# A change to a kernel

A Trainium2 kernel in raw Bass. Each change is traced through the code before it is run; then its result is given, and at the end why.

## The inputs

The reference program's inputs, by name, type and shape:

~~~text
L0_attn_x: float32 [8, 512, 128]
L0_attn_Wq: float32 [128, 1024]
L0_attn_Wk: float32 [128, 1024]
L0_attn_Wv: float32 [128, 1024]
L0_attn_pre_proj: float32 [16, 16]
L0_attn_post_proj: float32 [16, 16]
L0_attn_mem_k: float32 [16, 16, 64]
L0_attn_mem_v: float32 [16, 16, 64]
L0_attn_Wo: float32 [1024, 128]
L0_attn_bo: float32 [128]
L0_ffn_W1: float32 [8, 128, 256]
L0_ffn_b1: float32 [8, 256]
L0_ffn_W3: float32 [8, 128, 256]
L0_ffn_b3: float32 [8, 256]
L0_ffn_W2: float32 [8, 256, 128]
L0_ffn_b2: float32 [8, 128]
L0_ffn_Wg: float32 [128, 8]
L0_ffn_bg: float32 [8]
L0_ffn_Wf: float32 [128, 128]
L0_ffn_bf: float32 [128]
L1_attn_norm_w: float32 [128]
L1_attn_norm_b: float32 [128]
L1_attn_qkv_w: float32 [384, 128]
L1_attn_qkv_b: float32 [384]
L1_attn_proj_w: float32 [128, 128]
L1_attn_proj_b: float32 [128]
L1_ffn_Wr: float32 [128, 8]
L1_ffn_W1: float32 [8, 128, 512]
L1_ffn_b1: float32 [8, 512]
L1_ffn_W2: float32 [8, 512, 128]
L1_ffn_b2: float32 [8, 128]
~~~

## The kernel

This version passes the check below. Parts that the changes do not touch are left out, as marked.

~~~python
import itertools
from contextlib import ExitStack
import numpy as np
import concourse.bass as bass
from concourse import mybir
F32 = mybir.dt.float32
F32R = mybir.dt.float32r
U32 = mybir.dt.uint32
BF16 = mybir.dt.bfloat16
ALU = mybir.AluOpType
ACT = mybir.ActivationFunctionType
AX = mybir.AxisListType
P = 128
B, T, C = 8, 512, 128
NT = T // P
H, DH, NM = 16, 64, 16
HC = H * DH // P
NIT = H // 2
# ... lines 19 to 30 left out
KEYS = NM + T
UNITS = 2 * NT
BLOCKS = B * NT
TILES0 = 2 * B * NT + E0
SLOTS0 = TILES0 * P
# ... lines 36 to 41 stand in the diff
assert C == P and NS * P == ROWS_E and E1 == B and TILES0 % NT == 0
class Signal:
    def __init__(self, sem, per_row, preset=0):
        self.sem, self.per_row, self.preset = sem, per_row, preset
    def at(self, b, n):
        return b * self.per_row + (n + self.preset)
def build(nc, x, Wq, Wk, Wv, pre, post, mem_k, mem_v, Wo, bo, W1, b1, W3, b3, W2, b2, Wg, bg, Wf, bf,
          norm_w, norm_b, qkv_w, qkv_b, proj_w, proj_b, Wr, V1, c1, V2, c2, out, x0_slots, y0_slots, x_slots, y_slots):
    with ExitStack() as ctx:
        def sb(name, shape, dt=F32):
            return ctx.enter_context(nc.sbuf_tensor(name, shape, dt))
# ... lines 53 to 56 left out
        sc = ps("sc", [P, 5, 512])
        tr = ps("tr", [P, 512])
# ... lines 59 to 62 left out
        g_all = sb("g_all", [P, NIT, 2, NM])
# ... lines 64 to 77 left out
        ident_h = sb("ident_h", [P, P], BF16)
        causal = sb("causal", [P, P], BF16)
        before = sb("before", [P, P], BF16)
# ... lines 81 to 93 left out
        fb = sb("fb", [P, 7168])
        b13_b = fb[:, 0:4096].rearrange("p (e n) -> p e n", e=E0)
        w2f = fb[:, 4096:6144].rearrange("p (e m c) -> p e m c", e=E0, m=2)
        b2f_b = fb[:, 6144:7168].rearrange("p (e c) -> p e c", e=E0)
        scaled = fb[:, 0:4096].rearrange("p (c k n) -> p c k n", c=HC, k=4)
        v2 = fb[:, 0:4096].rearrange("p (e m c) -> p e m c", e=E1, m=HM1)
        xg = [fb[:, 5120 + 384 * i:5504 + 384 * i].rearrange("p (s c) -> p s c", c=C) for i in range(2)]
        c2_b = fb[:, 4096:5120].rearrange("p (e c) -> p e c", e=E1)
# ... lines 102 to 122 left out
        p0_pick = sb("p0_pick", [P, B, PICKS])
        take0 = sb("take0", [P, B, PICKS], U32)
        tile_e = sb("tile_e", [1, TILES0], mybir.dt.int32)
        x_hl = sb("x_hl", [P, 2, T], F32R)
# ... lines 127 to 140 stand in the diff
        sg = sb("sg", [P, NT, C])
        xn1T = sb("xn1T", [P, T])
        lg1 = sb("lg1", [P, NT, E1])
# ... lines 144 to 150 left out
        at = sb("at", [P, 4, PICKS])
# ... lines 152 to 161 left out
        k_flat = k_hl[:, :, :, :].rearrange("p a k n -> p (a k n)")
# ... lines 163 to 169 left out
        cmp0 = [fb[:, 4096 + 1024 * i:4096 + 1024 * (i + 1)].rearrange("p (b i j) -> p b i j", i=E0, j=E0) for i in range(2)]
        chosen0 = sb("chosen0", [P, BLOCKS, E0], BF16)
        ids0 = fb[:, 6144:6656].rearrange("p (i b) -> p i b", b=2 * BLOCKS)
        pk0 = fb[:, 6656:6912].rearrange("p (b e) -> p b e", e=E0)
        pm0 = fb[:, 6912:7168].rearrange("p (b e) -> p b e", e=E0)
# ... lines 175 to 286 left out
        mem_kept = sig("mem_kept", NIT * UNITS, 4)
        g_ready = [sig("g0_ready", NIT), sig("g1_ready", NIT)]
# ... lines 289 to 291 left out
        sc_ready = sig("sc_ready", NIT * UNITS)
        top_done = sig("top_done", NIT * UNITS)
        nmax_ready = sig("nmax_ready", NIT * UNITS)
        exp_done = sig("exp_done", NIT * UNITS)
        kept_ready = sig("kept_ready", NIT * UNITS, 4)
        rden_ready = sig("rden_ready", NIT * UNITS)
        attn_ready = sig("attn_ready", NIT * UNITS, 4)
        tr_ready = sig("tr_ready", NIT * UNITS, 4)
        attnT_ready = sig("attnT_ready", NIT * UNITS, 1)
# ... lines 301 to 364 left out
        out_ready = sig0("out_ready")
        stored = sem("stored")
        block = ctx.enter_context(nc.Block())
# ... lines 368 to 383 stand in the diff
            if name == "values1" and it < 0:
                return 0
            if name == "values1":
# ... lines 387 to 390 left out
        def misc_left(b, it, name):
            return misc_free.sem, misc_free.at(b, entry(name, it))
# ... lines 393 to 398 left out
        def c_bank(i):
            return sa[:, :] if i % 2 == 0 else bank(4)
# ... lines 401 to 412 left out
        def _(sp):
# ... lines 414 to 422 left out
            for dst, src in ((wg[:, :], Wg), (bg_b[:, :], row(bg).partition_broadcast(P))):
                sp.dma_start(dst, src).then_inc(loaded_v, 16)
            for dst, src in ((pre_col, pre), (wqT, Wq), (wkT, Wk)):
                if dst is pre_col:
                    for half in range(2):
                        sp.dma_start(pre_col[half * DH:(half + 1) * DH], heads_by_half(src, half)).then_inc(loaded_m, 16)
                else:
                    sp.dma_start(dst, src).then_inc(loaded_m, 16)
            sp.dma_start(ht[:, 0, 0:HC * NM].rearrange("p (c m) -> p c m", c=HC), mem_k).then_inc(loaded_n, 16)
            for h in range(P // NM):
                sp.dma_start(pre_row[h * NM:(h + 1) * NM], pre.rearrange("(g h) k -> h g k", g=2)[h:h + 1].to_broadcast(
                    [NM, 2, H])).then_inc(loaded_n, 16)
# ... lines 435 to 447 left out
            for dst, src in small:
                sp.dma_start(dst, src).then_inc(loaded_s, 16)
# ... lines 450 to 527 left out
        def _(pool):
# ... lines 529 to 583 left out
            for d in range(DUOS0):
# ... lines 585 to 588 left out
                pool.tensor_tensor(hu0[d % 2].rearrange("p (j n) -> p j n", j=2), hb0[d % 2][:, :, 0:HID0],
                                   hb0[d % 2][:, :, HID0:2 * HID0], ALU.mult).then_inc(hu0_ready, 1)
# ... lines 591 to 595 left out
            def split(dst, src):
                n = next(casts)
                pool.tensor_copy(dst[0], src).then_inc(cast_done, 1)
                pool.wait_ge(cast_done, n)
                return pool.tensor_tensor(dst[1], src, dst[0], ALU.subtract)
            def split_m(it, k):
                split([mt_hl[:, it, k, w, :] for w in range(2)], mt_all[:, it, k, :]).then_inc(mt_split, 1)
            def split_v1(e):
                split([v1_hl(e, w) for w in range(2)], v1[e]).then_inc(v1_split.sem, 1)
            def next_g(it, k):
                pool.tensor_copy(k_hl[:, :, k, 0:NM], g_hl[:, it % NIT, k, :, :]).then_inc(g_ready[k].sem, 1)
# ... lines 607 to 619 left out
            def picks(b):
# ... lines 621 to 632 left out
                pool.tensor_tensor(as_picks(1), pick[:, :, :, :], each(pos[:, :, :]), ALU.mult)
                pool.tensor_tensor(picked[:, 2, :, :], pick[:, :, :, :].rearrange("p k t e -> p (k t) e"),
                                   e_base[:, :].unsqueeze(1).to_broadcast([P, PICKS, E1]), ALU.mult)
# ... lines 636 to 644 left out
                pool.tensor_scalar(at[:, 1, :], of_pick[:, 1, :], float(CAP) - 0.5, THROWN, ALU.is_ge, ALU.mult)
# ... lines 646 to 649 left out
                pool.tensor_tensor(p_pick[:, bass.ds(b - 1, 1), :].rearrange("p o n -> p (o n)"), of_pick[:, 0, :], at[:, 2, :], ALU.mult)
# ... lines 651 to 666 left out
            def root1(b):
                pool.wait_ge(var1_ready.sem, var1_ready.at(b - 1, 1))
                pool.tensor_tensor(rstd1[:, bass.ds(b - 1, 1), :].rearrange("p o n -> p (o n)"),
                                   veps1[:, bass.ds(b - 1, 1), :].rearrange("p o n -> p (o n)"),
# ... lines 671 to 689 stand in the diff
                    normalise(b, v + 1, v)
                def gather0(n):
                    pool.indirect_dma_start(
                        out=y0_pick[:, n // NT, n % NT, :], out_offset=None, in_=y0_slots,
                        in_offset=bass.IndirectOffsetOnAxis(ap=put0[:, n:n + 1], axis=0)).then_inc(y0_taken.sem, 16)
                routing = picks(b) if tail else None
                for it in range(NIT):
# ... lines 697 to 704 stand in the diff
                                pool.wait_ge(v_in, 16 * (2 * E1 + 1))
                            if e >= 4:
                                n = it * UNITS if it < NIT - 1 else it * UNITS + 5
                                pool.wait_ge(sc_ready.sem, sc_ready.at(b, n))
                            split_v1(e)
                        if u == 0:
                            pool.wait_ge(sc_ready.sem, sc_ready.at(b, it * UNITS))
                            pool.nop(nofuse=True)
                            next_g(it, 1)
                        if u == 4 and not (last and it == NIT - 1):
                            pool.wait_ge(sc_ready.sem, sc_ready.at(b, it * UNITS + 4))
                            pool.nop(nofuse=True)
                            next_g(it + 1, 0)
                        if it == 0 and u == 7:
                            if tail:
# ... lines 720 to 725 left out
                        if tail and it == 1 and u == 2:
                            root(b)
                        if tail and (it, u) == (3, 1):
                            root1(b)
                        if tail and (it, u) in ((5, 5), (5, 6), (5, 7), (6, 0), (6, 1)):
                            next(routing)
                        if tail and (it, u) in SCATTER_AT:
# ... lines 733 to 740 left out
            for _ in picks(B):
# ... lines 742 to 757 left out
        def _(act):
            def copied(dst, src, stage, scale=1.0):
                act.wait_ge(su_pe, stage)
                act.activation(dst, src, ACT.Copy, scale=scale).then_inc(su_act, 1)
            def folds(first, dst):
                with act.Fori(0, 2) as i:
                    for j in range(2):
                        act.wait_ge(chunk_read.sem, (2 * HC) * i + ((first + j + 2) * HC))
                        act.activation(dst[:, bass.ds(4 * i + 2 * j, 2), :, :].rearrange("p a k c -> p (a k c)"),
                                       bank(j), ACT.Copy).then_inc(fold_copied.sem, 1)
# ... lines 768 to 774 left out
            for r in range(B):
# ... lines 776 to 780 left out
                act.activation(xn0T[r % 2], (tr, sa)[r % 2][:, :], ACT.Copy).then_inc(xn0T_ready, 1)
            for i in range(2):
                half = slice(16 * i, 16 * i + 16)
                act.wait_ge(logit0_ready, i + 1)
                act.activation(pr0[:, half, :], lg0[:, half, :], ACT.Exp).then_inc(gexp0_done, 1)
# ... lines 786 to 803 left out
            for e in range(E0):
                act.activation(w13_hl[:, e, 0, :], raw13[:, e, :], ACT.Copy).then_inc(w13_high, 1)
            def high0(q):
# ... lines 807 to 809 left out
                act.activation(x0T_hl[q % 2][0], tr[:, :], ACT.Copy).then_inc(x0T_high, 1)
# ... lines 811 to 815 left out
            def turned0(d):
# ... lines 817 to 819 left out
                act.activation(hh0T[d % 2], sa[:, :], ACT.Copy).then_inc(hh0T_ready, 1)
            def y0_out(q):
# ... lines 822 to 824 left out
                act.activation(y0_sb[q % 2], mbs[q % 2], ACT.Copy).then_inc(y0_copied, 1)
# ... lines 826 to 835 left out
            def evacuate(b, it, name, dst):
                act.wait_ge(*misc_done(b, it, name))
                return act.activation(dst, mb[:, :], ACT.Copy)
            def x_turned(b):
                act.wait_ge(xnT_ps.sem, xnT_ps.at(b, 1))
                act.activation(xnT[:, :], tr[:, :], ACT.Copy).then_inc(xnT_ready.sem, 1)
            def x_highs(b):
                act.wait_ge(xnT_ready.sem, xnT_ready.at(b, 1))
                act.wait_ge(sc_ready.sem, sc_ready.at(b, 0))
                act.activation(x_hl[:, 0, :], xnT[:, :], ACT.Copy).then_inc(x_high.sem, 1)
# ... lines 846 to 860 stand in the diff
            def row_tail(b):
                mem_turned(b - 1, 1)
                yield
                act.wait_ge(s0_ready.sem, s0_ready.at(b - 1, 1))
                act.activation(y0_pick[:, 0, :, :].rearrange("p t c -> p (t c)"), sa[:, :], ACT.Copy).then_inc(sa_read.sem, 1)
                yield
                act.wait_ge(xn1T_ps.sem, xn1T_ps.at(b - 1, 1))
                act.activation(xn1T[:, :], tr[:, :], ACT.Copy).then_inc(xn1T_ready.sem, 1)
                yield
                act.wait_ge(logit_ps.sem, logit_ps.at(b - 1, 1))
                act.activation(lg1[:, :, :], tr[:, 0:NT * E1].rearrange("p (t e) -> p t e", t=NT), ACT.Copy
# ... lines 872 to 874 left out
                act.activation(pr1[:, :, :], lg1[:, :, :], ACT.Exp).then_inc(gexp_done.sem, 1)
                yield
                act.wait_ge(pos_ps.sem, pos_ps.at(b - 1, 1))
                act.activation(pos[:, :, :].rearrange("p t e -> p (t e)"), tr[:, 0:NT * E1], ACT.Copy
# ... lines 879 to 881 left out
            def row(b, tail, last=False):
                rest = row_tail(b) if tail else None
                if tail:
                    turned(b, -2, -3)
                keys(b, 0, 0)
                if tail:
                    turned(b, -1, -2)
                for it in range(NIT):
                    for u in range(UNITS):
                        v = it * UNITS + u
                        if it == 0 and u < 3:
                            if u == 0 and tail:
                                turned(b, 0, -1)
                        else:
                            turned(b, v - 2, v - 3)
# ... lines 897 to 908 stand in the diff
                            x_turned(b + 1)
                        if tail:
                            for _ in range(ACT_TAIL.get((it, u), 0)):
# ... lines 912 to 925 left out
            def high(n):
                act.wait_ge(xg_turned.sem, n + 1)
                act.activation(xT_hl[n % 2][0], tr[:, 0:HALF], ACT.Copy).then_inc(xT_ready.sem, 1)
            def relu(n, m):
# ... lines 930 to 932 left out
                act.activation(hid[n % 2][m], bank(m)[:, 0:HALF], ACT.Relu, bias=c1c[:, n % E1, m:m + 1]
                               ).then_inc(up_act.sem, 1)
            def evacuate_c(i):
                name, r = stage(i)
                if name == "turn":
                    act.wait_ge(hT_ps.sem, r + 1)
                    act.activation(hnT[r % 2], c_bank(i), ACT.Copy).then_inc(hT_ready.sem, 1)
                if name == "v":
                    act.wait_ge(v_ps.sem, r + 1)
                    act.activation(vT[r % 2], c_bank(i), ACT.Identity, bias=v_bias[:, 0:1]).then_inc(vT_ready.sem, 1)
                if name == "cw":
                    act.wait_ge(cmax_ready.sem, r + 1)
                    act.activation(cw[:, r % 2, :], c_bank(i)[:, 0:C], ACT.Exp, bias=cmax[:, r % 2:r % 2 + 1],
                                   scale=float(1.0 / np.sqrt(T))).then_inc(cexp_done.sem, 1)
                if name == "cwT":
                    act.wait_ge(cwT_ps.sem, r + 1)
                    act.activation(cwT[:, r % 2, :], c_bank(i)[:, 0:C], ACT.Copy).then_inc(cwT_ready.sem, 1)
                if name == "apply":
                    act.wait_ge(aT_ps.sem, r + 1)
                    act.activation(aT[r % 2], c_bank(i), ACT.Copy).then_inc(aT_ready.sem, 1)
# ... lines 953 to 957 left out
            def hnorm(r):
                if r >= 2:
                    act.wait_ge(hT_ps.sem, r - 1)
                for t in range(NT):
                    ins = act.activation(hn[r % 2][:, t, :], xn_all[:, r, t * C:(t + 1) * C], ACT.Identity,
                                         bias=nbias1[:, r, t:t + 1], scale=rstd1[:, r, t:t + 1])
# ... lines 964 to 979 left out
            for n in range(UNITS_E):
# ... lines 981 to 998 left out
                if n == 1:
                    next(rest)
                    act.wait_ge(xn1_ready.sem, xn1_ready.at(B - 1, 1))
                    act.activation(xn_all[:, B - 1, :], flat(xn1), ACT.Copy).then_inc(xn1_kept.sem, 16)
# ... lines 1003 to 1011 left out
        def _(dve):
            for s in (chunk_read, fold_copied):
                dve.memset(den[:, 0:1], 0.0).then_inc(s.sem, s.preset)
# ... lines 1015 to 1038 left out
            def top2(pr, lg, rank, red_, a, b_, ties, n, exps):
# ... lines 1040 to 1050 left out
                other = pr.unsqueeze(2).to_broadcast([P, n, E0, E0])
# ... lines 1052 to 1122 left out
            def scale_chunks(first, src, col):
                with dve.Fori(0, 2) as i:
                    for j in range(2):
                        for c in range(HC):
                            dve.wait_ge(chunk_read.sem, (2 * HC) * i + ((first + j) * HC + c + 1))
                            dve.nop(nofuse=True)
                            dve.tensor_tensor(scaled[:, c, :, :], src[:, c, :].unsqueeze(1).to_broadcast([P, 4, C]),
                                              col[:, c, bass.ds(8 * i + 4 * j, 4)].unsqueeze(2).to_broadcast([P, 4, C]),
                                              ALU.mult).then_inc(chunk_ready, 1)
# ... lines 1132 to 1148 left out
            dve.tensor_scalar(qkvT[:, :, :].rearrange("p a c -> p (a c)"), qkv_raw, norm_w_col, None, ALU.mult)
            dve.drain()
            for s in (mem_kept, kept_ready, attn_ready, tr_ready, attnT_ready, av_done):
                dve.memset(den[:, 0:1], 0.0).then_inc(s.sem, s.preset)
                dve.drain()
            dve.memset(den[:, 1:2], 0.0).then_inc(su_done, 1)
            def low0(q):
                dve.wait_ge(x0T_high, q + 1)
                dve.tensor_tensor(x0T_hl[q % 2][1], tr[:, :], x0T_hl[q % 2][0], ALU.subtract).then_inc(x0T_low, 1)
            def hidden0(d):
# ... lines 1159 to 1161 left out
                for j in range(2):
                    e = dve.value_load(tile_e[0:1, 2 * d + j:2 * d + j + 1], min_val=0, max_val=E0 - 1)
                    ins = dve.tensor_tensor(hb0[d % 2][:, j, :], bank(2 * (d % 2) + j),
                                            b13_b[:, bass.ds(e, 1), :].rearrange("p o n -> p (o n)"), ALU.add)
                ins.then_inc(hb0_ready, 1)
            def silu0(d):
                dve.wait_ge(th0_ready, d + 1)
                dve.scalar_tensor_tensor(out=hh0[d % 2], in0=hh0[d % 2], scalar=1.0, in1=hu0[d % 2],
                                         op0=ALU.add, op1=ALU.mult).then_inc(hh0_ready, 1)
# ... lines 1171 to 1180 left out
            def x_lows(b):
                dve.wait_ge(x_high.sem, x_high.at(b, 1))
                dve.tensor_tensor(x_hl[:, 1, :], xnT[:, :], x_hl[:, 0, :], ALU.subtract).then_inc(x_low.sem, 1)
            def keys_low(b, it, k):
                dve.wait_ge(key_high.sem, key_high.at(b, 2 * it + k + 1))
                dve.nop(nofuse=True)
# ... lines 1187 to 1210 stand in the diff
                    dve.scalar_tensor_tensor(out=facc[:, t, :], in0=y0_pick[:, 0, t, :], scalar=p0_pick[:, bass.ds(b, 1), t],
                                             in1=bf_b[:, :], op0=ALU.mult, op1=ALU.add)
                yield
                dve.drain()
                for t in range(NT):
                    ins = dve.scalar_tensor_tensor(out=facc[:, t, :], in0=y0_pick[:, 1, t, :],
                                                   scalar=p0_pick[:, bass.ds(b, 1), NT + t],
                                                   in1=facc[:, t, :], op0=ALU.mult, op1=ALU.add)
# ... lines 1219 to 1221 left out
                dve.scalar_tensor_tensor(out=sg[:, :, :], in0=sg[:, :, :], scalar=1.0, in1=facc[:, :, :], op0=ALU.add, op1=ALU.mult)
                yield
            GATE_AT = ((5, 2), (5, 6), (6, 4))
            def row_tail(b):
# ... lines 1226 to 1228 left out
                dve.scalar_tensor_tensor(out=sg[:, :, :], in0=sg[:, :, :], scalar=0.5, in1=y0_pick[:, 0, :, :],
                                         op0=ALU.mult, op1=ALU.mult).then_inc(s0_used.sem, 1)
# ... lines 1231 to 1273 left out
                dve.reciprocal(red[:, 0:NT], red[:, 0:NT])
                yield
                dve.drain()
                dve.tensor_tensor(pr1[:, :, :], pr1[:, :, :], red[:, 0:NT].unsqueeze(2).to_broadcast([P, NT, E1]), ALU.mult)
                yield
                dve.drain()
                other = pr1[:, :, :].unsqueeze(2).to_broadcast([P, NT, E1, E1])
                own = pr1[:, :, :].unsqueeze(3).to_broadcast([P, NT, E1, E1])
                dve.tensor_tensor(cmpa[:, :, :, :], other, own, ALU.is_gt)
                dve.tensor_tensor(cmpb[:, :, :, :], other, own, ALU.is_equal)
                yield
                dve.drain()
                dve.tensor_tensor(cmpb[:, :, :, :], cmpb[:, :, :, :],
                                  ties1[:, :, :].unsqueeze(1).to_broadcast([P, NT, E1, E1]), ALU.mult)
# ... lines 1288 to 1301 left out
            def row(b, tail, last=False):
                rest = row_tail(b) if tail else None
                gating = row_gate(b)
                if tail:
                    keep(b, 0, -1)
                keys_low(b, 0, 0)
                for it in range(NIT):
                    for u in range(UNITS):
                        v = it * UNITS + u
# ... lines 1311 to 1319 stand in the diff
                        if (it, u) in GATE_AT:
                            next(gating)
                        if tail:
                            for _ in range(DVE_TAIL.get((it, u), 0)):
                                next(rest)
            dve.wait_ge(x1_in, 16)
# ... lines 1326 to 1330 left out
            keep(B, 0, -1)
            def low(n):
                dve.wait_ge(xT_ready.sem, n + 1)
                dve.tensor_tensor(xT_hl[n % 2][1], tr[:, 0:HALF], xT_hl[n % 2][0], ALU.subtract).then_inc(xT_low.sem, 1)
            def relu(n, m):
# ... lines 1336 to 1338 left out
                dve.tensor_scalar(hid[n % 2][m], bank(m)[:, 0:HALF], c1c[:, n % E1, m:m + 1], 0.0, ALU.add, ALU.max
# ... lines 1340 to 1350 left out
            def weights(r):
# ... lines 1352 to 1354 left out
                dve.reciprocal(csum[:, r % 2:r % 2 + 1], csum[:, r % 2:r % 2 + 1])
                dve.drain()
                dve.tensor_scalar(cw[:, r % 2, :], cw[:, r % 2, :], csum[:, r % 2:r % 2 + 1], None, ALU.mult
# ... lines 1358 to 1377 left out
            def evacuate_c(i):
# ... lines 1379 to 1394 left out
                if name == "cw":
# ... lines 1396 to 1398 left out
                    dve.tensor_scalar(cmax[:, r % 2:r % 2 + 1], cmax[:, r % 2:r % 2 + 1], float(-1.0 / np.sqrt(T)), None,
                                      ALU.mult).then_inc(cmax_ready.sem, 1)
# ... lines 1401 to 1407 left out
            for n in range(UNITS_E):
# ... lines 1409 to 1435 left out
                if n == E1 - 1:
                    dve.wait_ge(rstd1_ready.sem, rstd1_ready.at(B, 0))
                    dve.scalar_tensor_tensor(out=nbias1[:, :, :], in0=mv1[:, :, :, 0], scalar=-1.0, in1=rstd1[:, :, :],
                                             op0=ALU.mult, op1=ALU.mult).then_inc(nbias1_ready, 1)
# ... lines 1440 to 1445 left out
        def _(pe):
# ... lines 1447 to 1461 left out
            for r in range(B + 1):
                if r < B:
# ... lines 1464 to 1466 left out
                    turn((tr, sa)[r % 2], xn_all[:, r, :]).then_inc(xn0T_ps, 1)
# ... lines 1468 to 1478 left out
            for t in range(BLOCKS):
                n = BLOCKS - t
                ins = pe.matmul(bank(2)[:, (t + 1) * E0:(BLOCKS + 1) * E0], ones_h[:, :],
                                chosen0[:, t:t + 1, :].to_broadcast([P, n, E0]), start=False, stop=(t == BLOCKS - 1),
                                skip_group_check=True)
# ... lines 1484 to 1520 left out
            pe.matmul(bank(2)[:, 2 * C:2 * C + 1], qkv_raw[:, 2 * C:3 * C], norm_b_col, start=True, stop=True).then_inc(su_pe, 1)
# ... lines 1522 to 1524 left out
            def turned0(q):
# ... lines 1526 to 1528 left out
                turn(tr, xg0[q % 2].rearrange("p s c -> p (s c)")).then_inc(xg0_turned, 1)
            tile_of = {}
            def up0(d):
# ... lines 1532 to 1535 left out
                for j in range(2):
# ... lines 1537 to 1539 left out
                    for n, (w, x_) in enumerate(PARTS):
                        ins = pe.matmul(bank(2 * (d % 2) + j), x0T_hl[q % 2][x_][:, (i % NT) * P:(i % NT + 1) * P],
# ... lines 1542 to 1564 left out
            for d in range(DUOS0 + 3):
                if d < DUOS0:
                    up0(d)
                if d % 2 == 0 and d // 2 + 1 < GROUPS0:
                    turned0(d // 2 + 1)
                if 2 <= d < DUOS0 + 2:
                    hh_turned0(d - 2)
# ... lines 1572 to 1608 stand in the diff
                ins.then_inc(av_done.sem, 1)
            def misc(b, it, name, guard, pieces):
                pe.wait_ge(*guard)
                for at, width, lhsT, rhs, start, stop in pieces:
                    ins = pe.matmul(mb[:, at:at + width], lhsT, rhs, start=start, stop=stop)
                ins.then_inc(misc_ready.sem, 1)
                return misc_left(b, it, name)
            def keys(b, it, k, guard, first):
                if first:
                    pe.wait_ge(mt_split, 2 * it + k + 1)
                return misc(b, it, f"keys{k}", guard, [(0, T, mt_hl[:, it, k, w, :], x_hl[:, m, :], i == 0, i == 2)
                                                       for i, (w, m) in enumerate(PARTS)])
            def values(b, it, k, guard):
                return misc(b, it, f"values{k}", guard, [(t * C, C, xnT[:, t * P:(t + 1) * P], n_all[:, it, k, :], True, True)
                                                         for t in range(NT)])
            def x_turned(b, guard):
                if guard is not None:
                    pe.wait_ge(*guard)
                pe.wait_ge(xn_loaded.sem, xn_loaded.at(b, 16))
                pe.nop(nofuse=True)
                turn(tr, flat(xn)).then_inc(xnT_ps.sem, 1)
                return xnT_ready.sem, xnT_ready.at(b, 1)
            def mem_turned(b, g, guard):
                pe.wait_ge(*guard)
                pe.wait_ge(mem_kept.sem, mem_kept.at(b, NIT * UNITS * (g + 1) // 2))
                for t in range(NT):
                    ins = pe.transpose(tr[:, t * P:(t + 1) * P],
# ... lines 1636 to 1638 left out
            def mem_attend(b, g):
                pe.wait_ge(memT_ready.sem, memT_ready.at(b, g + 1))
                for t in range(NT):
                    ins = pe.matmul(sa[:, t * C:(t + 1) * C], memT[:, t * P:(t + 1) * P], r_all[:, g, :],
                                    start=False, stop=(g == 1), skip_group_check=True)
                return ins
            def xn1_turned(b, guard):
                pe.wait_ge(*guard)
                pe.wait_ge(xn1_ready.sem, xn1_ready.at(b - 1, 1))
                pe.nop(nofuse=True)
                turn(tr, flat(xn1)).then_inc(xn1T_ps.sem, 1)
                return xn1T_ready.sem, xn1T_ready.at(b - 1, 1)
            def logits(b, guard):
                pe.wait_ge(*guard)
                pe.wait_ge(xn1T_ready.sem, xn1T_ready.at(b - 1, 1))
                for t in range(NT):
                    ins = pe.matmul(tr[:, t * E1:(t + 1) * E1], xn1T[:, t * P:(t + 1) * P], wr[:, :], start=True, stop=True)
                ins.then_inc(logit_ps.sem, 1)
                return lg1_read.sem, lg1_read.at(b - 1, 1)
            def positions(b, guard):
                pe.wait_ge(*guard)
                pe.wait_ge(chosen_ready.sem, chosen_ready.at(b - 1, 1))
                for t in range(NT):
                    for s in range(t + 1):
                        ins = pe.matmul(tr[:, t * E1:(t + 1) * E1], before[:, :] if s == t else ones_h[:, :],
# ... lines 1664 to 1666 left out
            def row(b, tail, last=False):
                guard = (misc_free.sem, misc_free.at(b, 0)) if tail else (xnT_ready.sem, xnT_ready.at(b, 1))
                tr_left = None
                if tail:
# ... lines 1671 to 1673 left out
                guard = keys(b, 0, 0, guard, not tail)
                if tail:
                    turned(b, -1, -2)
                    attend(b, -2, -3)
                for it in range(NIT):
# ... lines 1679 to 1688 stand in the diff
                                    turned(b, 0, -1)
                                    attend(b, -1, -2)
                                if u == 1:
# ... lines 1692 to 1694 left out
                        else:
                            turned(b, v - 2, v - 3, tr_left)
                            tr_left = None
                            if v == 4:
                                if tail:
                                    pe.wait_ge(sa_read.sem, sa_read.at(b - 1, 1))
                                    pe.nop(nofuse=True)
                                pe.matmul(sa[:, :], ones_row[:, :], bo_row[:, :, :].to_broadcast([1, NT, C]),
# ... lines 1703 to 1712 stand in the diff
                        if tail and v == 1:
                            tr_left = mem_turned(b - 1, 1, (attnT_ready.sem, attnT_ready.at(b, 0)))
                        if it == 4 and u == 2:
                            tr_left = mem_turned(b, 0, turned_by)
                        if tail and (it, u) == (2, 2):
                            tr_left = xn1_turned(b, turned_by)
                        if tail and (it, u) == (3, 2):
                            tr_left = logits(b, turned_by)
                        if tail and (it, u) == (5, 2):
# ... lines 1722 to 1735 left out
            guard = mem_turned(B - 1, 1, (attnT_ready.sem, attnT_ready.at(B, 0)))
            def turned_in(n, guard=None):
                pe.wait_ge(xg_loaded[n % 2], 32 * (n // 2 + 1))
                pe.wait_ge(*(guard or (xT_low.sem, n)))
                for s in range(3):
                    w = P if s < 2 else HALF - 2 * P
                    ins = pe.transpose(tr[:, s * P:s * P + w], xg[n % 2][0:w, s, :], ident[0:w, 0:w])
                ins.then_inc(xg_turned.sem, 1)
            def up(n, m):
# ... lines 1745 to 1748 left out
                for i, (w, x_) in enumerate(PARTS):
# ... lines 1750 to 1805 left out
            pe.wait_ge(*misc_left(B - 1, NIT - 1, "values1"))
            turned_in(0, guard)
            mem_attend(B - 1, 1).then_inc(s0_ready.sem, 1)
            for n in range(UNITS_E):
# ... lines 1810 to 1812 left out
                if n == 2:
                    guard = logits(B, guard)
# ... lines 1815 to 1820 left out
                if n == 3:
                    guard = positions(B, (xT_low.sem, n + 2))
# ... lines 1823 to 1834 left out
                if n == 1:
                    guard = xn1_turned(B, (xT_low.sem, n + 2))
# ... lines 1837 to 1875 left out
~~~

## The check

Each version is built for the chip and then run in the instruction-level simulator with its race detector on. The run must end, and the outputs must be finite and agree with the reference within bounds. A version can fail by a data race, a semaphore race, a deadlock, NaN or inf, wrong values, a read of memory that it has not written, or a refusal by the build. The simulator fills memory that was never written with NaN and refuses most reads of bytes that still belong to an earlier tile.

## Change 1, to the kernel above

~~~diff
--- before.py
+++ after.py
@@ -36,6 +36,7 @@
 GROUPS0 = TILES0 // NT
 DUOS0 = TILES0 // 2
 CUTS0 = B * T // P
+T_OF = (1, 3, 2, 0, 0, 3, 2, 1)
 KEEP_AT = (0, 144, 416, 816, 1344)
 TURN_AT = (0, 128, 384, 768, 1280)
 PARTS = ((0, 0), (0, 1), (1, 0))
@@ -127,14 +128,16 @@
         g_hl = sb("g_hl", [P, NIT, 2, 2, NM], F32R)
         k_hl = sb("k_hl", [P, 2, 2, KEYS], F32R)
         wv = sb("wv", [P, NT, 2, C])
-        top8 = sb("top8", [P, NT, 8])
-        nmax = sb("nmax", [P, NT])
-        den = sb("den", [P, NT])
-        rden = sb("rden", [P, NT])
+        top8 = sb("top8", [P, UNITS, 8])
+        nmax = sb("nmax", [P, UNITS])
+        den = sb("den", [P, UNITS])
+        rden = sb("rden", [P, UNITS])
         ex = sb("ex", [P, KEEP_AT[-1]])
         kept = sb("kept", [P, KEEP_AT[-1]])
         attn = sb("attn", [P, TURN_AT[-1]])
         attnT = sb("attnT", [P, TURN_AT[-1]])
+        ex2, kept2, attn2 = fb[:, 5888:6304], fb[:, 6304:6720], fb[:, 6720:7104]
+        attnT2 = sb("attnT2", [P, 3 * P])
         attn_mem = sb("attn_mem", [P, NT, H, NM])
         memT = sb("memT", [P, T])
         y0_pick = sb("y0_pick", [P, 2, NT, C])
@@ -368,16 +371,29 @@
         def bank(i):
             return sc[:, i, :]
         mbs = [mb[:, :], bank(4)]
-        def score_slot(u):
-            t = u % NT
+        def score_slot(b, u):
+            i = u % UNITS
+            t = T_OF[i]
             n = NM + P * (t + 1)
             if n > 512:
                 return sc[:, 0:2, :].rearrange("p a n -> p (a n)")[:, 512 - NM - 256:512 - NM - 256 + n], n
-            return bank(2 + t)[:, 0:n], n
-        def keep_slot(a, u):
-            return a[:, KEEP_AT[u % NT]:KEEP_AT[u % NT + 1]]
-        def turn_slot(a, u):
-            return a[:, TURN_AT[u % NT]:TURN_AT[u % NT + 1]]
+            turn_ = 5 * ((b * NIT * UNITS + u) // UNITS) + {0: 0, 2: 1, 3: 2, 4: 2, 6: 3, 7: 4}[i]
+            at = n if i == 4 else 0
+            return bank(2 + turn_ % 3)[:, at:at + n], n
+        def bank_of(b, u):
+            return bank(2 + (5 * ((b * NIT * UNITS + u) // UNITS) + 2) % 3)
+        def keep_slot(a, a2, u):
+            i = u % UNITS
+            t = T_OF[i]
+            if i in (4, 7):
+                return a2[:, 0:KEEP_AT[1]] if t == 0 else a2[:, KEEP_AT[1]:KEEP_AT[2]]
+            return a[:, KEEP_AT[t]:KEEP_AT[t + 1]]
+        def turn_slot(a, a2, u):
+            i = u % UNITS
+            t = T_OF[i]
+            if i in (4, 7):
+                return a2[:, 0:P] if t == 0 else a2[:, P:3 * P]
+            return a[:, TURN_AT[t]:TURN_AT[t + 1]]
         def entry(name, it):
             if name == "keys0":
                 return 4 * it + 1 if it == 0 else 4 * it
@@ -671,19 +687,20 @@
                                    neghalf[:, 0:NT], ALU.pow).then_inc(rstd1_ready.sem, 1)
             V1_AT = ((0, 6), (1, 5), (2, 1), (2, 7), (3, 6), (4, 6), (6, 7), (7, 7))
             def normalise(b, n, u):
-                t = u % NT
-                src, dst = keep_slot(kept, u), turn_slot(attn, u)
+                i = u % UNITS
+                t = T_OF[i]
+                src, dst = keep_slot(kept, kept2, u), turn_slot(attn, attn2, u)
                 it, head = divmod(u, UNITS)
                 pool.wait_ge(rden_ready.sem, rden_ready.at(b, n))
                 pool.wait_ge(tr_ready.sem, tr_ready.at(b, n - 4))
                 pool.nop(nofuse=True)
-                pool.tensor_scalar(dst, src[:, NM:NM + P * (t + 1)], rden[:, t:t + 1], 1.0, ALU.mult, ALU.mult
+                pool.tensor_scalar(dst, src[:, NM:NM + P * (t + 1)], rden[:, i:i + 1], 1.0, ALU.mult, ALU.mult
                                    ).then_inc(attn_ready.sem, 1)
                 if u == 0:
                     pool.wait_ge(memT_ps.sem, memT_ps.at(b, 0))
                     pool.nop(nofuse=True)
                 pool.tensor_scalar(attn_mem[:, t, 2 * (it % NIT) + head // NT, :], src[:, 0:NM],
-                                   rden[:, t:t + 1], 1.0, ALU.mult, ALU.mult).then_inc(mem_kept.sem, 1)
+                                   rden[:, i:i + 1], 1.0, ALU.mult, ALU.mult).then_inc(mem_kept.sem, 1)
             def row(b, tail, last=False):
                 def norm(it, u):
                     v = it * UNITS + u
@@ -697,8 +714,8 @@
                     for u in range(UNITS):
                         if it or u or tail:
                             norm(it, u - 1)
-                        if not tail and it + 1 < NIT and u in (2, 5):
-                            split_m(it + 1, int(u == 5))
+                        if not tail and it + 1 < NIT and u in (1, 4):
+                            split_m(it + 1, int(u == 4))
                         if last and (it, u) in V1_AT:
                             e = V1_AT.index((it, u))
                             if e == 0:
@@ -846,15 +863,15 @@
             def keys(b, it, k):
                 evacuate(b, it, f"keys{k}", k_hl[:, 0, k, NM:KEYS]).then_inc(key_high.sem, 1)
             def exps(b, n, u):
-                t = u % NT
-                src, w = score_slot(u)
+                i = u % UNITS
+                src, w = score_slot(b, u)
                 act.wait_ge(nmax_ready.sem, nmax_ready.at(b, n))
-                act.activation(keep_slot(ex, u), src, ACT.Exp, bias=nmax[:, t:t + 1]).then_inc(exp_done.sem, 1)
+                act.activation(keep_slot(ex, ex2, u), src, ACT.Exp, bias=nmax[:, i:i + 1]).then_inc(exp_done.sem, 1)
             def turned(b, n, u):
-                t = u % NT
+                t = T_OF[u % UNITS]
                 act.wait_ge(tr_ready.sem, tr_ready.at(b, n))
                 act.wait_ge(av_done.sem, av_done.at(b, n - 4))
-                act.activation(turn_slot(attnT, u), tr[:, 0:P * (t + 1)], ACT.Copy).then_inc(attnT_ready.sem, 1)
+                act.activation(turn_slot(attnT, attnT2, u), tr[:, 0:P * (t + 1)], ACT.Copy).then_inc(attnT_ready.sem, 1)
             def mem_turned(b, g):
                 act.wait_ge(memT_ps.sem, memT_ps.at(b, g + 1))
                 act.activation(memT[:, :], tr[:, :], ACT.Copy).then_inc(memT_ready.sem, 1)
@@ -897,12 +914,14 @@
                         if it == NIT - 1 and u == 7 and not last:
                             x_highs(b + 1)
                         exps(b, v + 1, v)
-                        if u == 0:
-                            keys(b, it, 1)
-                        if u == 4 and it + 1 < NIT:
+                        if v == 0:
+                            keys(b, 0, 1)
+                        if u == 7 and it + 1 < NIT:
+                            keys(b, it + 1, 1)
+                        if u == 3 and it + 1 < NIT:
                             keys(b, it + 1, 0)
-                        if u == 3 or (u == 7 and it + 1 < NIT) or (u == 4 and it == NIT - 1):
-                            k = int(u != 3)
+                        if u in (1, 5):
+                            k = int(u == 5)
                             act.wait_ge(av_done.sem, av_done.at(b, it * UNITS + (k - 1) * NT))
                             evacuate(b, it, f"values{k}", wv[:, :, k, :]).then_inc(misc_free.sem, 1)
                         if it == NIT - 1 and u == 5 and not last:
@@ -1187,24 +1206,24 @@
                 dve.tensor_tensor(k_hl[:, 1, k, NM:KEYS], mb[:, :], k_hl[:, 0, k, NM:KEYS], ALU.subtract
                                   ).then_inc(misc_free.sem, 1)
             def top(b, n, u):
-                t = u % NT
-                src, w = score_slot(u)
+                i = u % UNITS
+                src, w = score_slot(b, u)
                 dve.wait_ge(sc_ready.sem, sc_ready.at(b, n))
                 dve.nop(nofuse=True)
-                dve.max(top8[:, t, :], src).then_inc(top_done.sem, 1)
+                dve.max(top8[:, i, :], src).then_inc(top_done.sem, 1)
                 dve.wait_ge(top_done.sem, top_done.at(b, n))
-                dve.tensor_scalar(nmax[:, t:t + 1], top8[:, t, 0:1], -1.0, None, ALU.mult
+                dve.tensor_scalar(nmax[:, i:i + 1], top8[:, i, 0:1], -1.0, None, ALU.mult
                                   ).then_inc(nmax_ready.sem, 1)
             def keep(b, n, u):
-                t = u % NT
-                src, w = score_slot(u)
+                i = u % UNITS
+                src, w = score_slot(b, u)
                 dve.wait_ge(exp_done.sem, exp_done.at(b, n))
                 dve.wait_ge(mem_kept.sem, mem_kept.at(b, n - 4))
-                dve.scalar_tensor_tensor(out=keep_slot(kept, u), in0=src, scalar=top8[:, t, 7:8],
-                                         in1=keep_slot(ex, u), op0=ALU.is_ge, op1=ALU.mult,
-                                         accum_out=den[:, t:t + 1]).then_inc(kept_ready.sem, 1)
+                dve.scalar_tensor_tensor(out=keep_slot(kept, kept2, u), in0=src, scalar=top8[:, i, 7:8],
+                                         in1=keep_slot(ex, ex2, u), op0=ALU.is_ge, op1=ALU.mult,
+                                         accum_out=den[:, i:i + 1]).then_inc(kept_ready.sem, 1)
                 dve.wait_ge(kept_ready.sem, kept_ready.at(b, n))
-                dve.reciprocal(rden[:, t:t + 1], den[:, t:t + 1]).then_inc(rden_ready.sem, 1)
+                dve.reciprocal(rden[:, i:i + 1], den[:, i:i + 1]).then_inc(rden_ready.sem, 1)
             def row_gate(b):
                 dve.wait_ge(y0_taken.sem, y0_taken.at(b, 16 * PICKS))
                 for t in range(NT):
@@ -1311,9 +1330,11 @@
                         top(b, v + 1, v)
                         if it == NIT - 1 and u == 7 and not last:
                             x_lows(b + 1)
-                        if u == 1:
+                        if v == 1:
+                            keys_low(b, 0, 1)
+                        if u == 0 and it:
                             keys_low(b, it, 1)
-                        if u == 5 and it + 1 < NIT:
+                        if u == 4 and it + 1 < NIT:
                             keys_low(b, it + 1, 0)
                         if v:
                             keep(b, v, v - 1)
@@ -1572,37 +1593,52 @@
                 if d >= 3:
                     down0(d - 3)
             def scores(b, n, u):
-                t = u % NT
-                it, k = u // UNITS, u % UNITS // NT
-                dst, w = score_slot(u)
-                if u % NT == 0:
-                    pe.wait_ge(g_ready[k].sem, g_ready[k].at(b, it + 1))
-                    pe.wait_ge(*misc_left(b, it, f"keys{k}"))
+                i = u % UNITS
+                it, k = u // UNITS, i // NT
+                if i == 4:
+                    return
+                dst, w = score_slot(b, u)
+                for k_ in {0: (0,), 3: (1,)}.get(i, ()):
+                    pe.wait_ge(g_ready[k_].sem, g_ready[k_].at(b, it + 1))
+                    pe.wait_ge(*misc_left(b, it, f"keys{k_}"))
                 pe.wait_ge(kept_ready.sem, kept_ready.at(b, n - 4))
+                t = T_OF[i]
+                at = slice(t * P, (t + 1) * P)
+                if i == 3:
+                    other, _ = score_slot(b, u + 1)
+                    both = bank_of(b, u)[:, 0:2 * w].rearrange("p (k n) -> p k n", k=2)
+                    for j, (a, m) in enumerate(PARTS):
+                        pe.matmul(both, x_hl[:, a, at], k_hl[:, m, 0:2, 0:w], start=(j == 0), stop=False,
+                                  skip_group_check=True)
+                    pe.matmul(dst[:, w - P:w], ident_h[:, :], causal[:, :], start=False, stop=True,
+                              skip_group_check=True).then_inc(sc_ready.sem, 1)
+                    pe.matmul(other[:, w - P:w], ident_h[:, :], causal[:, :], start=False, stop=True,
+                              skip_group_check=True).then_inc(sc_ready.sem, 1)
+                    return
                 cut = w if w <= 512 else w - 256
                 for lo, hi in ((0, cut), (cut, w)):
                     if lo == hi:
                         continue
-                    for i, (a, m) in enumerate(PARTS):
-                        pe.matmul(dst[:, lo:hi], x_hl[:, a, t * P:(t + 1) * P], k_hl[:, m, k, lo:hi],
-                                  start=(i == 0), stop=(i == 2 and hi < w), skip_group_check=True)
+                    for j, (a, m) in enumerate(PARTS):
+                        pe.matmul(dst[:, lo:hi], x_hl[:, a, at], k_hl[:, m, k, lo:hi],
+                                  start=(j == 0), stop=(j == 2 and hi < w), skip_group_check=True)
                 pe.matmul(dst[:, w - P:w], ident_h[:, :], causal[:, :], start=False, stop=True,
                           skip_group_check=True).then_inc(sc_ready.sem, 1)
             def turned(b, n, u, tr_left=None):
-                t = u % NT
+                t = T_OF[u % UNITS]
                 pe.wait_ge(attn_ready.sem, attn_ready.at(b, n))
                 pe.wait_ge(*(tr_left or (attnT_ready.sem, attnT_ready.at(b, n - 1))))
-                src = turn_slot(attn, u)
+                src = turn_slot(attn, attn2, u)
                 for j in range(t + 1):
                     ins = pe.transpose(tr[:, j * P:(j + 1) * P], src[:, j * P:(j + 1) * P], ident[:, :])
                 ins.then_inc(tr_ready.sem, 1)
             def attend(b, n, u):
-                t = u % NT
+                t = T_OF[u % UNITS]
                 k = u % UNITS // NT
-                if t == 0:
+                if u % NT == 0:
                     pe.wait_ge(*misc_left(b, u // UNITS, f"values{k}"))
                 pe.wait_ge(attnT_ready.sem, attnT_ready.at(b, n))
-                src = turn_slot(attnT, u)
+                src = turn_slot(attnT, attnT2, u)
                 for j in range(t + 1):
                     ins = pe.matmul(sa[:, t * C:(t + 1) * C], src[:, j * P:(j + 1) * P], wv[:, j, k, :],
                                     start=False, stop=False, skip_group_check=True)
@@ -1679,10 +1715,6 @@
                     for u in range(UNITS):
                         v = it * UNITS + u
                         scores(b, v + 1, v)
-                        if u == 3:
-                            guard = values(b, it, 0, guard)
-                        if u == 7 and it + 1 < NIT:
-                            guard = values(b, it, 1, guard)
                         if it == 0 and u < 3:
                             if tail:
                                 if u == 0:
@@ -1703,10 +1735,14 @@
                                           start=True, stop=False, skip_group_check=True)
                             if v >= 4:
                                 attend(b, v - 3, v - 4)
-                        if u == 0:
-                            guard = keys(b, it, 1, guard, not tail)
-                        if u == 4:
-                            guard = keys(b, it + 1, 0, guard, not tail) if it + 1 < NIT else values(b, it, 1, guard)
+                        if v == 0:
+                            guard = keys(b, 0, 1, guard, not tail)
+                        if u == 7 and it + 1 < NIT:
+                            guard = keys(b, it + 1, 1, guard, not tail)
+                        if u == 3 and it + 1 < NIT:
+                            guard = keys(b, it + 1, 0, guard, not tail)
+                        if u in (1, 5):
+                            guard = values(b, it, int(u == 5), guard)
                         if it == 4 and u == 7:
                             mem_attend(b, 0)
                         turned_by = (attnT_ready.sem, attnT_ready.at(b, v - 2))
~~~

### Trace

1. The hunks in order.
   - Constants: `T_OF = (1,3,2,0,0,3,2,1)` sets a new tile order.
   - Buffers: `top8`, `nmax`, `den` and `rden` widen to UNITS. `ex2`, `kept2` and `attn2` are cut from `fb[5888:7104]`, and `attnT2` is new.
   - `score_slot`: PSUM banks 2..4 rotate by `turn_`, and units 3 and 4 share one bank.
   - Pool: `normalise` indices change, and `split_m` moves to u 1 and 4.
   - ACT: `exps` and `turned` use the new slots, and the evacuations move.
   - DVE: `top` and `keep` use the new slots, and `keys_low` moves.
   - PE: unit 3 computes units 3 and 4 together, and `keys` and `values` move.

2. Is each head covered? Units 0..3 give t = 1,3,2,0 and units 4..7 give 0,3,2,1. Each half is a permutation, so `attn_mem` and `sa[:, t*C:...]` get every tile once. Covered.

3. Do the extra buffers fit and stay apart? `ex2` is 5888:6304 (416) and serves 0:144 and 144:416. `kept2` is 6304:6720, the same. `attn2` is 6720:7104 (384) and serves 0:128 and 128:384. `attnT2` is 384 wide. `xg` ends at 5120+384+384 = 5888, and `v2` and `c2_b` end at 5120.
   - The range does overlap `w2f`, `b2f_b`, `ids0`, `pk0` and `pm0` of the first phase. The first `ex2` write needs `nmax_ready`, which DVE raises after `sc_ready` from PE, so the earlier DVE and PE work lies before it.
   - Other views of `fb` in the left-out lines cannot be judged.

4. Do the SBUF slots keep four units of distance? t=3 uses units 1, 5, 9, and t=2 uses 2, 6, 10. Main t=1 uses 0 and 8, main t=0 uses 3 and 11, and the second set uses 4, 12 and 7, 15. The smallest distance is 4. `keep` waits `mem_kept.at(b, n - 4)`, `normalise` waits `tr_ready` n-4, and ACT `turned` waits `av_done` n-4. All of these match.

5. Bank reuse by `scores`. Turns are u0:0, u2:1, u3/u4:2, u6:3, u7:4, u8:5, u10:6, u11:7. With mod 3, u6 follows u0, u7 follows u2, u8 follows u3/u4, u10 follows u6, and u11 (with u12) follows u7.
   - At v=8, n=9 and the wait is `kept_ready` 5, so units 0..4 are done.
   - At v=11 the wait is 8, so unit 7 is done.
   - Units 1 and 5 in banks 0 and 1 are 4 apart. Over a row there are 40 turns, and the formula carries b, so `keep(b, 0, -1)` gives turn 5*(8b-1)+4, the same bank as its writer. Reuse is ordered.

6. Does the misc chain keep its order? Old: keys0(0), keys1(0), values0(0), keys0(1), values1(0), keys1(1). New by u: pre, 0, 1, 3, 5, 7, which is the same order. The last iteration gives values0 at 1 and values1 at 5. `entry` therefore still matches. ACT runs keys1(0) at v=0, values0 at u1, keys0(1) at u3, values1 at u5 and keys1(1) at u7. DVE lows come at v=1, u=4 and u=8.
   - Deadlock check: PE values0 at v=1 needs the DVE low of keys1(0), which comes after `top` of unit 1, already scored. PE keys1(1) at v=7 needs ACT values1 at u5, which waits `av_done` it*8, met from `it` 1 on by the attend at PE u3. PE values0(1) at v=9 needs the DVE low at v=8. PE `attend` of unit 4 at v=8 needs values1, evacuated at ACT u5. No cycle appears.
   - `split_m` k=0 at Pool u1 precedes PE keys0 at u3, and k=1 at u4 precedes keys1 at u7.

7. Are the key buffers safe? The unit-3 matmul reads `k_hl[:, m, 0:2, 0:w]`, w=144, for both heads. It waits `g_ready[1]` and `misc_left` of keys1. Head 0 is overwritten after PE keys0(it+1), issued at u3 behind the scores. The Trainium skill's TensorE page says matmuls complete in program order, so `misc_ready` covers those reads. Head 1 is overwritten after keys1 at u7, likewise. `next_g(it+1, 0)` waits `sc_ready` 4, raised after all three PARTS matmuls. In the last iteration ACT evacuates values1 before `x_turned(b + 1)`, so `xnT` has been read. Closed.

8. Is the joint output legal? It spans 2*144 = 288 fp32 columns, inside one 512-column bank. `start=True` on the first clears the whole bank once, and the causal matmuls use `start=False` and add. The values are right.

9. When may a reader enter that bank? Unit 3 ends in two matmuls. `dst[:, w - P:w]` (columns 16..143) carries `.then_inc(sc_ready.sem, 1)`, then `other[:, w - P:w]` (columns 160..287) carries a second increment. In row 0 these make `sc_ready` 4 and 5. DVE `top` for unit 3 has n=4: `dve.wait_ge(sc_ready.sem, sc_ready.at(b, n))` is met at 4, and then `dve.max(top8[:, i, :], src)` reads columns 0..143 of the same bank.
   - Does anything order that read behind the second causal matmul? The only wait is for 4, and the following waits on `top_done` concern DVE itself. The increment to 5 is not awaited until `top` of unit 4. PE is issuing the second matmul back to back. Nothing orders them.
   - The bytes differ, but the bank and all four quadrants are the same. The Trainium skill's PSUM page says two engines on one bank and quadrant collide even at disjoint columns, and that the guard must be by bank.

10. Is there a second pair in that bank? After `nmax_ready` 4, ACT `exps` of unit 3 reads columns 0..143. DVE goes on to `keep` of unit 2 and then `top` of unit 4, reading columns 144..287. That `top` waits `sc_ready` 5 only, not `exp_done` 4. The same PSUM page counts reads against reads too. The old `bank(2 + t)` gave consecutive units different banks, so these are new pairs.

11. A lesser question is `bank(2 + turn_ % 3)` when b is a runtime value, as `bass.ds(b - 1, 1)` hints. The loop over rows is left out, so this stays open.

12. Weighing. Slots, reuse distances, misc order and values hold. The PE write of unit 4's causal part against the DVE read of unit 3, in one bank with no wait between, is present in every iteration from the first. The ACT and DVE reads add a second pair. The forecast is a PSUM bank conflict, reported as a data race. The doubt is whether the detector judges by bank where the columns are disjoint.

Verdict before the run: it fails with a data race (chance of passing: 32 in 100).

### Result

The version failed with a data race.

~~~text
PsumBankConflict: PSUM bank conflict (core 0): DVE READ(sc) and the earlier PE WRITE(sc) both use PSUM bank 4, partitions 0-31, and nothing orders them: the earlier instruction is PE instruction #823 and engine DVE is only synchronized with PE instructions through #822.
Prior Instruction I-22228 :  PE Matmult out=[dt.float32@sc_set+2208:[[2560, 128], [1, 128]]] in=[dt.bfloat16@causal_set:[[128, 128], [1, 128]], dt.bfloat16@ident_h_set:[[128, 128], [1, 128]]] start_tensor_calc=False stop_tensor_calc=True tile_size=(128, 128) tile_position=(0, 0)  update:S[sc_ready]++1
Current Instruction I-12039 : DVE Max out=[dt.float32@top8_set+24:[[64, 128], [1, 8]]] in=[dt.float32@sc_set+2048:[[2560, 128], [1, 144]]]  update:S[top_done]++1
~~~

## Trying a fix

Step 9 names it: PE #823, at `sc` offset 2208, is unit 4's causal write, while `Max` at 2048 waits only for #822. Step 10 adds `exps(3)` beside `top(4)`; `exps(4)` beside `keep(3)` is the same slip. Each needs a bank-wide order.

~~~diff
--- before.py
+++ after.py
@@ -866,4 +866,6 @@
                 i = u % UNITS
                 src, w = score_slot(b, u)
+                if i == 4:
+                    act.wait_ge(kept_ready.sem, kept_ready.at(b, n - 1))
                 act.wait_ge(nmax_ready.sem, nmax_ready.at(b, n))
                 act.activation(keep_slot(ex, ex2, u), src, ACT.Exp, bias=nmax[:, i:i + 1]).then_inc(exp_done.sem, 1)
@@ -1209,5 +1211,7 @@
                 i = u % UNITS
                 src, w = score_slot(b, u)
-                dve.wait_ge(sc_ready.sem, sc_ready.at(b, n))
+                if i == 4:
+                    dve.wait_ge(exp_done.sem, exp_done.at(b, n - 1))
+                dve.wait_ge(sc_ready.sem, sc_ready.at(b, n + int(i == 3)))
                 dve.nop(nofuse=True)
                 dve.max(top8[:, i, :], src).then_inc(top_done.sem, 1)
~~~

The first read now waits for both causal writes. After that the shared bank is read strictly as `top(3)`, `exps(3)`, `top(4)`, `keep(3)`, `exps(4)`, `keep(4)`. Each new wait names work that its producer reaches without the waiter, so no printed cycle appears. The remaining risk is a fault that the first one hid: other views of `fb`, the rotating banks at row boundaries, or left-out waits of the last phase that relied on the old unit order. Chance of passing: 69 in 100.

The patched version passed the check.

The run confirms that the three waits together are enough for the check; the patched version was not run on a chip. It does not show what either wait beside the one for both causal matmuls does alone, and those two stand on the code. The patch cures the fault and keeps the shared bank. It gives up the overlap of `exps` of unit 3 with `top` of unit 4, and of `exps` of unit 4 with `keep` of unit 3.

## Why change 1 failed

The deciding rule is the Trainium skill's PSUM page: accesses by two engines to one bank and quadrant must be ordered, whatever the address, reads against reads included. Before the change `score_slot` gave consecutive units different banks, and one unit's `top`, `exps` and `keep` were ordered by its own semaphores.

A chip is exposed too: where the accesses overlap in time, the PSUM page reports an error status and mostly wrong read data. Neither version was run on a chip.

The trace in hindsight. Step 9 decided it, with the true pair of accesses. Step 10's second pair is real by the code, but no run reported it. The step omitted a third, ACT's unit 4 read against `keep` of unit 3. The patched version orders both.

Step 3 is false in "`v2` and `c2_b` end at 5120": `v2` is `fb[:, 0:4096]`, and only `c2_b` ends at 5120. Its list of first-phase overlaps also omits `cmp0`, which reaches 6144. That step rested partly on left-out lines.

The first result settles step 12's doubt: the checker judges by bank. The build went through, so step 11's bank formula was accepted, and the patched version's pass shows no fault from it or from the `fb` overlaps in the run that was checked.

To carry over. When a change packs two units' scores into one PSUM bank, check that every read by another engine is ordered, one way or the other, against every matmul into the bank that touches the same quadrants, and that the ACT and DVE reads of both halves are ordered against each other, even where the columns are disjoint.
